# Vision tower with latent attention, a state-space scan and two expert layers

A Trainium2 kernel in raw Bass, and a series of changes to it. Each change is traced through the code, then its result is given.

The kernel carries 592 tokens of width 256 through attention, a sorted expert layer, a selective scan and a second expert layer, with the residual in `h`. Each engine runs its own instruction stream, and explicit semaphores order the streams: a transfer adds 16 when its data has landed, and a compute instruction adds 1. In the first expert layer the gpsimd queue scatters token rows into the DRAM buffer `by_expert`, whose rows were first filled with zeros, and loads items of 256 rows into the slots of `xe`. The tensor, scalar and vector engines then run `iters0` trips of transpose, up matmul, Gelu, down matmul and copy into `ysb`, while the sync queue brings in weights and gpsimd stores the results back into `by_expert`. At the end gpsimd gathers the rows into `yg`, and the vector engine adds them to `h` with their gates.

## The inputs

The reference program's inputs, by name, type and shape:

~~~text
x: float32 [16, 3, 96, 96]
L0_tok_W: float32 [256, 768]
L0_tok_b: float32 [256]
L0_tok_cls_token: float32 [1, 1, 256]
L0_tok_pos_embed: float32 [1, 37, 256]
L0_attn_W_kv: float32 [256, 64]
L0_attn_g_kv: float32 [64]
L0_attn_W_kdec: float32 [64, 256]
L0_attn_W_vdec: float32 [64, 256]
L0_attn_W_q: float32 [256, 128]
L0_attn_W_qdec: float32 [128, 256]
L0_attn_W_krope: float32 [256, 512]
L0_attn_W_qrope: float32 [128, 512]
L0_attn_W_o: float32 [256, 256]
L0_ffn_shared_up: float32 [1, 256, 1024]
L0_ffn_shared_down: float32 [1, 1024, 256]
L0_ffn_routed_up: float32 [8, 256, 1024]
L0_ffn_routed_down: float32 [8, 1024, 256]
L0_ffn_router_w: float32 [256, 8]
L1_attn_w_in: float32 [256, 256]
L1_attn_w_x: float32 [256, 96]
L1_attn_w_dt: float32 [64, 256]
L1_attn_b_dt: float32 [256]
L1_attn_A_log: float32 [256, 16]
L1_attn_Dp: float32 [256]
L1_ffn_gate_weight: float32 [64, 256]
L1_ffn_e_bias: float32 [64]
L1_ffn_w1: float32 [64, 128, 256]
L1_ffn_w2: float32 [64, 256, 128]
L1_ffn_w3: float32 [64, 128, 256]
L1_ffn_shared_gate: float32 [256, 256]
L1_ffn_shared_up: float32 [256, 256]
L1_ffn_shared_down: float32 [256, 256]
~~~

## The kernel

This version passes the check below. Parts that the changes do not touch are left out, as marked.

~~~python
from contextlib import ExitStack
import numpy as np
import concourse.bass as bass
from concourse import mybir
F32 = mybir.dt.float32
BF16 = mybir.dt.bfloat16
ALU = mybir.AluOpType
ACT = mybir.ActivationFunctionType
AX = mybir.AxisListType
P = 128
B = 16
T = 37
NT = B * T
NTILE = -(-NT // P)
ROWS = [min(P, NT - P * t) for t in range(NTILE)]
NPAD = NTILE * P
HALF = NT // 2
D = 256
KP = 768 // P
LN_EPS = 1e-5
RMS_EPS = 1e-6
NH, HD, RD = 16, 16, 32
R_KV, R_Q = 64, 128
SCALE = float(HD + RD) ** -0.5
IMGS = 3
GR = IMGS * T
GROUPS = [(g * GR, min(GR, NT - g * GR)) for g in range(-(-NT // GR))]
NG = len(GROUPS)
MASKED = -1e30
SCR_ROPE = 16 * NT + NG * NH * 32 + 4 * NT + 2 * NT + 4 * P
# ... lines 31 to 34 left out
SHARED = SLOTS0
TS = 2 * P
ITEMS0 = (K0 * NT + (E0 - 1) * (TS - 1)) // TS
CHUNKS = -(-NT // TS)
NS = 16
R_DT = 64
DT_MIN, DT_MAX = 0.001, 0.1
E1, F1 = 66, 128
NR1, NGRP, TOPG, TOPK = 64, 8, 4, 8
CAP = 256
SCALE1 = 2.5
SLOTS1 = 3
NI = 72
W1C = 2 * 2 * F1 + D
REMOVED = -3e38
def vit_tower(nc, A, out):
    ctx = ExitStack()
    with ctx:
        def sb(name, shape, dt=F32):
            return ctx.enter_context(nc.sbuf_tensor(name, shape, dt))
        def sem(name):
            return ctx.enter_context(nc.semaphore(name))
        PS = ctx.enter_context(nc.psum_tensor("PS", [P, 8, 512], F32))
# ... lines 58 to 67 left out
        upperb = sb("upperb", [P, P], BF16)
        maskb = sb("maskb", [GR, 4, GR], BF16)
        ones64 = sb("ones64", [R_KV, R_KV])
        before = sb("before", [P, 8, 8])
# ... lines 72 to 88 left out
        SCR = 22800
# ... lines 90 to 98 left out
                                    **{c: s for c, s in zip(names[1:], shape[1:])})
                out_.append(v)
                at += n
            assert at <= SCR, at
            return out_
        w0up = sb("w0up", [P, SLOTS0 + 1, 2, F0])
        w0dn = sb("w0dn", [P, SLOTS0 + 1, FT0, D])
        w0flat = w0up[:, :, :, :].rearrange("p s c f -> p (s c f)")
        patches = w0flat[:, 0:KP * NT].rearrange("p (k n) -> p k n", k=KP)
        wtok = w0dn[:, 0, 0:KP, :]
        rowsel = w0dn[0:T + 2, 1, 0:3, :].rearrange("p a b -> p (a b)")[:, 0:NT]
        posb = w0dn[0:T + 2, 2, 0, :]
        (qk, vpad, OT, kvn, qc, wkac, rt) = views(
            (P, (2, 4, 2, NT)), (GR, (NG, NH, 32)), (P, (4, NT)), (R_KV, (NT,)), (P, (NT,)), (R_KV, (4, P)),
            (P, (2, 4, NT)))
        rope_at = SCR_ROPE
        prob = scratch[0:GR, rope_at:rope_at + 3 * 8 * GR].rearrange("p (b h n) -> p b h n", b=3, h=8)
        probT = scratch[0:GR, rope_at + 3 * 8 * GR:rope_at + 5 * 8 * GR].rearrange("p (b h n) -> p b h n", b=2, h=8)
        kv_sb, sq, rms, rrms = (w0flat[0:R_KV, 3072 + k * NT:3072 + (k + 1) * NT] for k in range(4))
        wkar = w0flat[:, 0:1024].rearrange("p (c m n) -> p c m n", c=2, m=4)
        wkbr = w0flat[:, 1024:2048].rearrange("p (c m n) -> p c m n", c=2, m=4)
        wqa = w0flat[:, 2048:2560].rearrange("p (m n) -> p m n", m=4)
        wqb = w0flat[:, 2560:3072].rearrange("p (m n) -> p m n", m=4)
        mx = sb("mx", [GR, NH])
        rsum = sb("rsum", [GR, NH])
        (hT0, xe, xeT, ysb, yg) = views((P, (FT0, NT)), (P, (SLOTS0, 2 * D)), (P, (2, 2, TS)), (P, (2, 2 * D)),
                                        (P, (K0, NTILE, D)))
        by_expert = nc.dram_tensor("by_expert", (ITEMS0 + SLOTS0, 2, P, D), F32, kind="Internal").ap()
        zeros = sb("zeros", [P, D])
        chosen0b = sb("chosen0b", [P, NTILE, 8], BF16)
        nitems = sb("nitems", [P, 8])
        upto_items = sb("upto_items", [P, 8])
        first_slot = sb("first_slot", [P, 8])
        ones8 = sb("ones8", [P, 8])
        slot_of = sb("slot_of", [P, NTILE, 8])
        slots8 = sb("slots8", [P, NTILE, 8])
        slots = sb("slots", [P, K0, NTILE], mybir.dt.uint32)
        gate_k = sb("gate_k", [P, K0, NTILE])
        item_cmp = sb("item_cmp", [1, ITEMS0 + SLOTS0, 8])
        place2 = sb("place2", [1, ITEMS0 // SLOTS0])
        item_e = sb("item_e", [1, ITEMS0 + SLOTS0])
        items = sb("items", [1, ITEMS0 + SLOTS0 + 1], mybir.dt.int32)
        lg0 = sb("lg0", [P, NTILE, 8])
        p0 = sb("p0", [P, NTILE, 8])
# ... lines 143 to 146 left out
        BA = 4
# ... lines 148 to 188 left out
        std_ready = sem("std_ready")
        xn_ready = sem("xn_ready")
        xT_mm = sem("xT_mm")
        xT_lo = sem("xT_lo")
        xT_hi = sem("xT_hi")
        kv_mm, kv_ready, sq_ready, ms_mm, rms_ready, kvn_ready = (
            sem(n) for n in ("kv_mm", "kv_ready", "sq_ready", "ms_mm", "rms_ready", "kvn_ready"))
        qc_mm, qc_ready = sem("qc_mm"), sem("qc_ready")
        rope_mm, rope_read, rope_done = sem("rope_mm"), sem("rope_read"), sem("rope_done")
        v_mm, v_ready, v_ones = sem("v_mm"), sem("v_ready"), sem("v_ones")
        s_mm, s_shift, p_ready = sem("s_mm"), sem("s_shift"), sem("p_ready")
        exp_ready, sums_ready = sem("exp_ready"), sem("sums_ready")
        pt_mm, pt_ready = sem("pt_mm"), sem("pt_ready")
        pv_mm, o_ready, wo_mm = sem("pv_mm"), sem("o_ready"), sem("wo_mm")
        h_attn = sem("h_attn")
        r0_mm, r0_shift, r0_exp = sem("r0_mm"), sem("r0_shift"), sem("r0_exp")
        up_in = [sem(f"up_in{s}") for s in range(SLOTS0 + 1)]
        dn_in = [sem(f"dn_in{s}") for s in range(SLOTS0 + 1)]
        zeros_ready, cleared, chosen0_ready, pos0_mm = (
            sem(n) for n in ("zeros_ready", "cleared", "chosen0_ready", "pos0_mm"))
        items_ready, slots_ready, sorted_out = sem("items_ready"), sem("slots_ready"), sem("sorted_out")
        xe_in = [sem(f"xe_in{s}") for s in range(SLOTS0)]
        y_out = [sem(f"y_out{s}") for s in range(SLOTS0)]
        yg_in = [sem(f"yg_in{t}") for t in range(NTILE)]
        y_all_out = sem("y_all_out")
        xeT_mm, xeT_ready = sem("xeT_mm"), sem("xeT_ready")
        up_mm, gelu_done, y_mm, y_taken = sem("up_mm"), sem("gelu_done"), sem("y_mm"), sem("y_taken")
        u_mm, u_ready, dtl_mm, dtl_ready = sem("u_mm"), sem("u_ready"), sem("dtl_mm"), sem("dtl_ready")
        b_mm, b_ready, c_mm, c_ready = sem("b_mm"), sem("b_ready"), sem("c_mm"), sem("c_ready")
        dt_mm, sp_abs, sp_ln, sp_max = sem("dt_mm"), sem("sp_abs"), sem("sp_ln"), sem("sp_max")
        dt_ready, dtu_ready, a_exp, a_ready = sem("dt_ready"), sem("dtu_ready"), sem("a_exp"), sem("a_ready")
        c3_ready, inp3_ready = sem("c3_ready"), sem("inp3_ready")
        g_mm, inp_ready, ring_ready, du_ready = sem("g_mm"), sem("inp_ready"), sem("ring_ready"), sem("du_ready")
        barA_ready, ib_mm, cb_mm, scanned = sem("barA_ready"), sem("ib_mm"), sem("cb_mm"), sem("scanned")
        hc_ready, hc_used, yscan_mm = sem("hc_ready"), sem("hc_used"), sem("yscan_mm")
        r1_mm, sig_ready, chosen_ready, pos_mm = sem("r1_mm"), sem("sig_ready"), sem("chosen_ready"), sem("pos_mm")
        w1_in = [sem(f"w1_in{s}") for s in range(SLOTS1)]
        count_mm, active_ready, place_mm, onehot_ready, lists_mm, lists_ready = (
# ... lines 227 to 230 left out
        YG = [(0, 1), (2, 3), (4,)]
        @block.sync
        def _(sp):
# ... lines 234 to 241 left out
                              (sinT[:, :], "sinT"), (wvdec[:, :], "wvdec"), (wo[:, :, :], "wo"),
                              (maskb[:, :, :], "maskb"), (identb[:, :], "identb")):
                sp.dma_start(dst, A[name]).then_inc(attn_in, 16)
            sp.wait_ge(embed_mm, NTILE)
            for dst, name in ((wqa, "wqa"), (wqb, "wqb"), (wkar, "wkar"), (wkbr, "wkbr")):
                sp.dma_start(dst, A[name]).then_inc(attn2_in, 16)
            for dst, name in ((rw0[:, :, :], "rw0"), (gw1[:, :, :], "gw1"), (e_bias[:, :], "e_bias"),
                              (before[:, :, :], "before"), (onesb[:, :], "onesb"), (upperb[:, :], "upperb"),
                              (validb[:, :], "validb"), (upto[:, :], "upto"), (place[:, :], "place"),
                              (numbers[:, :], "numbers")):
                sp.dma_start(dst, A[name]).then_inc(route_in, 16)
            for dst, name in ((w_in[:, :, :], "w_in"), (w_x[:, :, :], "w_x"), (w_dt[:, :], "w_dt"),
                              (b_dt[:, :], "b_dt"), (a_log[:, :, :], "a_log"), (d_p[:, :], "d_p"),
                              (sel[:, :, :], "sel")):
                sp.dma_start(dst, A[name]).then_inc(scan_in, 16)
            sp.dma_start(w0dn[:, SHARED], A["w0dn"][0]).then_inc(dn_in[SHARED], 16)
            sp.wait_ge(rope_mm, 8)
            sp.dma_start(w0up[:, SHARED], A["w0up"][0]).then_inc(up_in[SHARED], 16)
            sp.wait_ge(zeros_ready, 1)
            runs = (ITEMS0 + SLOTS0) * 2
            sp.dma_start(by_expert.rearrange("i j p d -> (i j p) d").rearrange("(p r) d -> p r d", r=runs),
                         zeros[:, :].unsqueeze(1).broadcast_to([P, runs, D])).then_inc(cleared, 16)
            for s in range(2):
                sp.dma_start(w1s[:, s, :], A["w1"][NR1 + s]).then_inc(w1_in[s], 16)
            sp.wait_ge(items_ready, 1)
            iters0 = sp.value_load(items[0:1, ITEMS0 + SLOTS0:ITEMS0 + SLOTS0 + 1], min_val=2, max_val=ITEMS0 // SLOTS0)
            for s in range(SLOTS0):
                e = sp.value_load(items[0:1, s:s + 1], min_val=1, max_val=E0 - 1)
                sp.dma_start(w0up[:, s], A["w0up"][e]).then_inc(up_in[s], 16)
                sp.dma_start(w0dn[:, s], A["w0dn"][e]).then_inc(dn_in[s], 16)
            with sp.Fori(0, iters0 - 1) as i:
                for s in range(SLOTS0):
                    e = sp.value_load(items[0:1, bass.ds(i * SLOTS0 + (SLOTS0 + s), 1)], min_val=1, max_val=E0 - 1)
                    sp.wait_ge(up_mm, i * (SLOTS0 * 4) + (FT0 + (s + 1) * 4))
                    sp.dma_start(w0up[:, s], A["w0up"][e]).then_inc(up_in[s], 16)
                    sp.wait_ge(y_mm, i * SLOTS0 + (3 + s + 1))
                    sp.dma_start(w0dn[:, s], A["w0dn"][e]).then_inc(dn_in[s], 16)
            sp.wait_ge(lists_ready, 1)
            iters = sp.value_load(lists[0:1, 2 * NI:2 * NI + 1], min_val=2, max_val=-(-NR1 // SLOTS1))
            for s in range(SLOTS1):
# ... lines 282 to 286 left out
                for s in range(SLOTS1):
                    e = sp.value_load(lists[0:1, bass.ds(i * SLOTS1 + (SLOTS1 + s), 1)], min_val=0, max_val=NR1 - 1)
                    sp.wait_ge(y1_mm, i * (SLOTS1 * 3) + (6 + (s + 1) * 3))
                    sp.dma_start(w1s[:, s, :], A["w1"][e]).then_inc(w1_in[s], 16)
            for t in range(NTILE):
                sp.wait_ge(y1_taken, iters * (3 * SLOTS1) + (6 + t // 2 + 1))
                sp.dma_start(out[t * P:t * P + ROWS[t], :], h[0:ROWS[t], t, :]).then_inc(out_done, 16)
            sp.wait_ge(out_done, 16 * NTILE)
        @block.gpsimd
        def _(pool):
            nc.gpsimd.memset(vpad[:, :, :, HD:32], 0.0).then_inc(v_ones, 1)
            nc.gpsimd.memset(zeros[:, :], 0.0).then_inc(zeros_ready, 1)
            for idx in range(8):
                which, m = idx // 4, idx % 4
                pool.wait_ge(rope_read, idx + 1)
                r = rt[:, idx % 2]
                nc.gpsimd.tensor_tensor(qk[:, which, m, 0, :], r[:, 0, :], r[:, 1, :], ALU.subtract)
                nc.gpsimd.tensor_tensor(qk[:, which, m, 1, :], r[:, 2, :], r[:, 3, :], ALU.add).then_inc(rope_done, 1)
            for u in range(2 * NG):
                rows = GROUPS[u // 2][1]
                x = u % 2
                pool.wait_ge(sums_ready, u + 1)
                nc.gpsimd.tensor_tensor(prob[0:rows, u % 3, :, 0:rows], prob[0:rows, u % 3, :, 0:rows],
                                        rsum[0:rows, 8 * x:8 * x + 8].unsqueeze(2).broadcast_to([rows, 8, rows]),
                                        ALU.mult).then_inc(p_ready, 1)
            rows_by_expert = by_expert.rearrange("i j p d -> (i j p) d")
            pool.wait_ge(items_ready, 1)
            iters0 = pool.value_load(items[0:1, ITEMS0 + SLOTS0:ITEMS0 + SLOTS0 + 1], min_val=2, max_val=ITEMS0 // SLOTS0)
            pool.wait_ge(cleared, 16)
            pool.wait_ge(slots_ready, 1)
            for t in range(NTILE):
                for k in range(K0):
                    nc.gpsimd.indirect_dma_start(
                        rows_by_expert, bass.IndirectOffsetOnAxis(ap=slots[0:ROWS[t], k, t:t + 1], axis=0),
                        xn[0:ROWS[t], t, :], None).then_inc(sorted_out, 16)
            pool.wait_ge(sorted_out, 16 * NTILE * K0)
            for s in range(SLOTS0):
                pool.dma_start(xe[:, s, :].rearrange("p (j d) -> p j d", j=2),
                               by_expert[s].rearrange("j p d -> p j d")).then_inc(xe_in[s], 16)
            with pool.Fori(0, iters0) as i:
                for s in range(SLOTS0):
                    pool.wait_ge(xeT_mm, i * SLOTS0 + (s + 1))
                    pool.dma_start(xe[:, s, :].rearrange("p (j d) -> p j d", j=2),
                                   by_expert[i * SLOTS0 + (SLOTS0 + s)].rearrange("j p d -> p j d")).then_inc(xe_in[s], 16)
                    pool.wait_ge(y_taken, i * SLOTS0 + (6 + s + 1))
                    pool.dma_start(by_expert[i * SLOTS0 + s].rearrange("j p d -> p j d"),
                                   ysb[:, s, :].rearrange("p (j d) -> p j d", j=2)).then_inc(y_out[s], 16)
            for s in range(SLOTS0):
                pool.wait_ge(xe_in[s], iters0 * 16 + 16)
            for s in range(SLOTS0):
                pool.wait_ge(y_out[s], iters0 * 16)
            pool.sem_inc(y_all_out, 1)
            pool.wait_ge(y_all_out, 1)
            for t in range(NTILE):
                for k in range(K0):
                    nc.gpsimd.indirect_dma_start(
                        yg[0:ROWS[t], k, t, :], None, rows_by_expert,
                        bass.IndirectOffsetOnAxis(ap=slots[0:ROWS[t], k, t:t + 1], axis=0)).then_inc(yg_in[t], 16)
        @block.scalar
        def _(act):
            steps = [0]
            def link(ins):
                steps[0] += 1
                ins.then_inc(act_step, 1)
                act.wait_ge(act_step, steps[0])
            def layernorm(l):
                act.wait_ge(var_ready, l + 1)
                nc.scalar.activation(std[:, :], mv[:, :, 1], ACT.Sqrt, bias=LN_EPS).then_inc(std_ready, 1)
                act.wait_ge(xT_mm, l + 1)
                nc.scalar.copy(xT[:, 1, :], PS[:, 2:4, :].rearrange("p b n -> p (b n)")[:, 0:NPAD]).then_inc(xT_hi, 1)
# ... lines 357 to 365 left out
            for i in range(NG // 2):
                act.wait_ge(v_mm, i + 1)
                rows = GR if i < NG // 2 - 1 else None
                if rows:
                    nc.scalar.copy(vpad[:, 2 * i:2 * i + 2, :, 0:HD],
                                   PS[0:GR, 4 + i, :].rearrange("p (g h d) -> p g h d", g=2, h=NH)).then_inc(v_ready, 1)
                else:
                    last = GROUPS[-1][1]
                    nc.scalar.copy(vpad[:, 2 * i, :, 0:HD],
                                   PS[0:GR, 4 + i, 0:D].rearrange("p (h d) -> p h d", h=NH))
                    nc.scalar.copy(vpad[0:last, 2 * i + 1, :, 0:HD],
                                   PS[0:last, 4 + i, D:2 * D].rearrange("p (h d) -> p h d", h=NH)).then_inc(v_ready, 1)
            def exps(u):
                rows = GROUPS[u // 2][1]
                p = prob[0:rows, u % 3, :, 0:rows]
                act.wait_ge(s_shift, u + 1)
                nc.scalar.activation(p, p, ACT.Exp, scale=SCALE).then_inc(exp_ready, 1)
# ... lines 383 to 385 left out
            for kind, unit in SCHEDULE:
                g, x = divmod(unit, 2)
                c0, rows = GROUPS[g]
                if kind == "P":
                    if unit >= 2:
                        act.wait_ge(pv_mm, unit - 1)
                    for q in range(2):
                        k = 2 * unit + q
                        act.wait_ge(pt_mm, k + 1)
                        nc.scalar.copy(probT[0:rows, x, 4 * q:4 * q + 4, 0:rows],
                                       PS[0:rows, 4 + k % 3, 0:4 * GR].rearrange("p (c n) -> p c n", c=4)[:, :, 0:rows]).then_inc(pt_ready, 1)
                elif kind == "S":
                    exps(unit)
                elif kind == "V" and x:
                    act.wait_ge(pv_mm, unit + 1)
                    nc.scalar.copy(OT[:, :, c0:c0 + rows],
                                   PS[:, 7, 0:4 * GR].rearrange("p (m n) -> p m n", m=4)[:, :, 0:rows]).then_inc(o_ready, 1)
            layernorm(1)
            act.wait_ge(r0_shift, 1)
# ... lines 405 to 410 left out
            act.wait_ge(items_ready, 1)
            iters0 = act.value_load(items[0:1, ITEMS0 + SLOTS0:ITEMS0 + SLOTS0 + 1], min_val=2, max_val=ITEMS0 // SLOTS0)
            with act.Fori(0, iters0) as i:
                for s in range(SLOTS0):
                    for z in range(4):
                        act.wait_ge(up_mm, i * (SLOTS0 * 4) + (FT0 + s * 4 + z + 1))
                        nc.scalar.activation(hT0[:, 2 * z:2 * z + 2, s * TS:(s + 1) * TS],
                                             PS[:, z, :].rearrange("p (f n) -> p f n", f=2), ACT.Gelu).then_inc(gelu_done, 1)
            layernorm(2)
# ... lines 420 to 450 left out
            def silu_of(x):
                for n in range(2):
                    act.wait_ge(gu_mm, x * 2 + (n + 1))
                    nc.scalar.activation(silu_g[:, n, :], PS[:, 2 * n, 0:HALF], ACT.Silu).then_inc(silu_ready, 1)
# ... lines 455 to 462 left out
        def _(dve):
            steps = [0]
            def step(ins):
                steps[0] += 1
                ins.then_inc(dve_step, 1)
            def settle():
                dve.wait_ge(dve_step, steps[0])
            def link(ins):
                step(ins)
                settle()
# ... lines 473 to 486 left out
            def rank_of(score):
                sj = score.unsqueeze(2).broadcast_to([P, NTILE, 8, 8])
                se = score.unsqueeze(3).broadcast_to([P, NTILE, 8, 8])
                step(nc.vector.tensor_tensor(cmp_gt[:, :, :, :], sj, se, ALU.is_gt))
                link(nc.vector.tensor_tensor(cmp_eq[:, :, :, :], sj, se, ALU.is_equal))
                link(nc.vector.tensor_tensor(cmp_eq[:, :, :, :].rearrange("p t e j -> p t (e j)"),
                                             cmp_eq[:, :, :, :].rearrange("p t e j -> p t (e j)"),
                                             before[:, :, :].rearrange("p e j -> p (e j)").unsqueeze(1).broadcast_to([P, NTILE, 64]),
                                             ALU.mult))
                link(nc.vector.tensor_tensor(cmp_gt[:, :, :, :], cmp_gt[:, :, :, :], cmp_eq[:, :, :, :], ALU.add))
                link(nc.vector.tensor_reduce(rank[:, :, :], cmp_gt[:, :, :, :], AX.X, ALU.add))
# ... lines 498 to 514 left out
            def table(tab):
                return tab[:, :].unsqueeze(1).broadcast_to([P, 8, T])
            for idx in range(8):
                b0 = 4 * (idx % 2)
# ... lines 519 to 527 left out
            def shift_scores(u):
                g, x = divmod(u, 2)
                rows = GROUPS[g][1]
                m8 = mx[0:rows, 8 * x:8 * x + 8].rearrange("p (j m) -> p j m", j=2)
                S = PS[0:rows, 2 * x:2 * x + 2, 0:4 * GR].rearrange("p j (m n) -> p j m n", m=4)[:, :, :, 0:rows]
                dve.wait_ge(s_mm, u + 1)
                link(nc.vector.tensor_reduce(m8, S, AX.X, ALU.max))
                if u >= 3:
                    dve.wait_ge(pt_mm, 2 * (u - 3) + 2)
                nc.vector.tensor_tensor(prob[0:rows, u % 3, :, 0:rows].rearrange("p (j m) n -> p j m n", j=2), S,
                                        m8.unsqueeze(3).broadcast_to([rows, 2, 4, rows]), ALU.subtract).then_inc(s_shift, 1)
            def sums(u):
                rows = GROUPS[u // 2][1]
                rs = rsum[0:rows, 8 * (u % 2):8 * (u % 2) + 8]
                dve.wait_ge(exp_ready, u + 1)
                if u >= 2:
                    dve.wait_ge(p_ready, u - 1)
                link(nc.vector.tensor_reduce(rs, prob[0:rows, u % 3, :, 0:rows], AX.X, ALU.add))
                nc.vector.reciprocal(rs, rs).then_inc(sums_ready, 1)
# ... lines 547 to 558 left out
            def over_e(v, n=8):
                return v[:, :].unsqueeze(2).broadcast_to([P, NTILE, n])
            link(nc.vector.tensor_reduce(r5[:, :], logits, AX.X, ALU.max))
            nc.vector.tensor_tensor(lg0[:, :, :], logits, over_e(r5), ALU.subtract).then_inc(r0_shift, 1)
# ... lines 563 to 568 left out
            nc.vector.scalar_tensor_tensor(chosen0b[:, :, :], rank[:, :, :], float(K0), over_e(validb), ALU.is_lt,
                                           ALU.mult).then_inc(chosen0_ready, 1)
            for tiles in YG:
                a, b = tiles[0], tiles[-1] + 1
                nc.vector.tensor_tensor(h[:, a:b, :], h[:, a:b, :], xn[:, a:b, :], ALU.add).then_inc(y_taken, 1)
            step(nc.vector.memset(ones8[:, :], 1.0))
            dve.wait_ge(pos0_mm, 1)
            earlier0 = PS[:, 7, 64:64 + NTILE * 8].rearrange("p (t e) -> p t e", t=NTILE)
            tokens_of = PS[:, 7, 112:120]
            link(nc.vector.tensor_scalar(nitems[:, :], tokens_of, 0.0, None, ALU.is_gt))
            for k in range(1, CHUNKS):
                link(nc.vector.scalar_tensor_tensor(nitems[:, :], tokens_of, float(k * TS), nitems[:, :], ALU.is_gt, ALU.add))
            link(nc.vector.tensor_tensor_scan(upto_items[:, :], ones8[:, :], nitems[:, :], 0.0, ALU.mult, ALU.add))
            step(nc.vector.tensor_tensor(item_cmp[:, :, :],
                                         upto_items[0:1, :].unsqueeze(1).broadcast_to([1, ITEMS0 + SLOTS0, 8]),
                                         place[0:1, 0:ITEMS0 + SLOTS0].unsqueeze(2).broadcast_to([1, ITEMS0 + SLOTS0, 8]),
                                         ALU.is_lt))
            step(nc.vector.tensor_scalar(place2[:, :], place[0:1, 0:ITEMS0].rearrange("p (i s) -> p i s", s=SLOTS0)[:, :, 0],
                                         upto_items[0:1, 7:8], None, ALU.is_le))
            link(nc.vector.tensor_tensor(first_slot[:, :], upto_items[:, :], nitems[:, :], ALU.subtract))
            step(nc.vector.tensor_reduce(item_e[:, :], item_cmp[:, :, :], AX.X, ALU.add))
            step(nc.vector.tensor_scalar(first_slot[:, :], first_slot[:, :], float(TS), 1.0, ALU.mult, ALU.add))
            link(nc.vector.tensor_reduce(counts[:, 0:1], place2[:, :], AX.X, ALU.add))
            link(nc.vector.tensor_scalar(items[:, 0:ITEMS0 + SLOTS0], item_e[:, :], float(E0 - 2), 1.0, ALU.min, ALU.add))
            nc.vector.tensor_scalar(items[:, ITEMS0 + SLOTS0:ITEMS0 + SLOTS0 + 1], counts[:, 0:1], 2.0, None,
                                    ALU.max).then_inc(items_ready, 1)
            link(nc.vector.tensor_tensor(slot_of[:, :, :], earlier0,
                                         first_slot[:, :].unsqueeze(1).broadcast_to([P, NTILE, 8]), ALU.add))
            link(nc.vector.tensor_tensor(slot_of[:, :, :], slot_of[:, :, :], chosen0b[:, :, :], ALU.mult))
            for t in range(NTILE):
# ... lines 599 to 602 left out
            for k in range(K0):
                link(nc.vector.tensor_tensor(rank[:, :, :], slot_of[:, :, :],
                                             slots8[:, :, k:k + 1].broadcast_to([P, NTILE, 8]), ALU.is_equal))
                link(nc.vector.tensor_tensor(rank[:, :, :], rank[:, :, :], p0[:, :, :], ALU.mult))
                link(nc.vector.tensor_reduce(gate_k[:, k, :], rank[:, :, :], AX.X, ALU.add))
            dve.wait_ge(y_taken, 3)
            for grp, tiles in enumerate(YG):
                dve.wait_ge(y_mm, grp + 1)
                for t in tiles:
                    last = nc.vector.tensor_tensor(h[0:ROWS[t], t, :], PS[0:ROWS[t], 4 + grp, (t % 2) * D:(t % 2 + 1) * D],
                                                   h[0:ROWS[t], t, :], ALU.add)
                last.then_inc(y_taken, 1)
            iters0 = dve.value_load(items[0:1, ITEMS0 + SLOTS0:ITEMS0 + SLOTS0 + 1], min_val=2, max_val=ITEMS0 // SLOTS0)
            dve.wait_ge(xeT_mm, 1)
            nc.vector.tensor_copy(xeT[:, 0].rearrange("p c n -> p (c n)"), PS[:, 7, :]).then_inc(xeT_ready, 1)
            with dve.Fori(0, iters0) as i:
                for s in range(SLOTS0):
                    dve.wait_ge(xeT_mm, i * SLOTS0 + (s + 2))
                    nc.vector.tensor_copy(xeT[:, 1 - s].rearrange("p c n -> p (c n)"), PS[:, 7, :]).then_inc(xeT_ready, 1)
                    dve.wait_ge(y_out[s], i * 16)
                    dve.wait_ge(y_mm, i * SLOTS0 + (3 + s + 1))
                    nc.vector.tensor_copy(ysb[:, s, :], PS[:, 4 + s, :]).then_inc(y_taken, 1)
            dve.wait_ge(y_taken, 6)
            for t in range(NTILE):
                dve.wait_ge(yg_in[t], 16 * K0)
                for k in range(K0):
                    link(nc.vector.scalar_tensor_tensor(h[0:ROWS[t], t, :], yg[0:ROWS[t], k, t, :],
                                                        gate_k[0:ROWS[t], k, t:t + 1], h[0:ROWS[t], t, :],
                                                        ALU.mult, ALU.add))
            layernorm(2)
            dve.wait_ge(a_exp, 1)
            nc.vector.tensor_scalar(a_neg[:, :, :], a_neg[:, :, :], -1.0, None, ALU.mult).then_inc(a_ready, 1)
            nc.vector.memset(barA.rearrange("p r (b t) -> p r b t", b=B)[:, :, :, 0:1], 0.0).then_inc(ring_ready, 1)
            def split3(parts, x):
                link(nc.vector.tensor_copy(parts[0:NS, :], x))
                link(nc.vector.tensor_tensor(rest[:, 0, :], x, parts[0:NS, :], ALU.subtract))
                link(nc.vector.tensor_copy(parts[32:32 + NS, :], rest[:, 0, :]))
                link(nc.vector.tensor_copy(mid_b[:, :], rest[:, 0, :]))
                link(nc.vector.tensor_tensor(rest[:, 1, :], rest[:, 0, :], mid_b[:, :], ALU.subtract))
                return nc.vector.tensor_copy(parts[64:64 + NS, :], rest[:, 1, :])
# ... lines 643 to 667 left out
            IB = PS[:, 3:5, :].rearrange("p b n -> p (b n)")[:, 0:NT]
            CB = PS[:, 5:7, :].rearrange("p b n -> p (b n)")[:, 0:NT]
# ... lines 670 to 690 left out
            def hidden(x):
                for n in range(2):
                    dve.wait_ge(silu_ready, x * 2 + (n + 1))
                    nc.vector.tensor_tensor(hT1[:, n * HALF:(n + 1) * HALF], silu_g[:, n, :], PS[:, 2 * n + 1, 0:HALF],
                                            ALU.mult).then_inc(hT_ready, 1)
            def add_output(x, gate):
                for grp, tiles in enumerate(YG):
                    dve.wait_ge(y1_mm, x * 3 + (grp + 1))
                    dve.wait_ge(y1_taken, x * 3 + (grp + 1))
                    for t in tiles:
                        y = PS[0:ROWS[t], 4 + grp, (t % 2) * D:(t % 2 + 1) * D]
                        if gate is None:
                            last = nc.vector.tensor_tensor(h[0:ROWS[t], t, :], y, h[0:ROWS[t], t, :], ALU.add)
                        else:
                            last = nc.vector.scalar_tensor_tensor(h[0:ROWS[t], t, :], y, gate(t), h[0:ROWS[t], t, :],
                                                                  ALU.mult, ALU.add)
                    last.then_inc(y1_taken, 1)
# ... lines 708 to 711 left out
            link(nc.vector.tensor_tensor(sfc[:, :, :], scores[:, :, :],
                                         e_bias[:, :].unsqueeze(1).broadcast_to([P, NTILE, NR1]), ALU.add))
            for t in range(NTILE):
                for g in range(NGRP):
# ... lines 716 to 721 left out
            link(nc.vector.tensor_tensor(tmp[:, :, :].rearrange("p t (g e) -> p (t g) e", g=NGRP),
                                         sfc[:, :, :].rearrange("p t (g e) -> p (t g) e", g=NGRP),
                                         gscore[:, :, :].rearrange("p t g -> p (t g)").unsqueeze(2).broadcast_to([P, NTILE * NGRP, 8]),
                                         ALU.mult))
            for t in range(NTILE):
# ... lines 727 to 767 left out
        def _(pe):
            mm = nc.tensor.matmul
            def transpose_xn(l):
                if l == 0:
                    pe.wait_ge(ident_in, 16)
                for t in range(NTILE):
                    pe.wait_ge(xn_ready, NTILE * l + t + 1)
                    for c in range(2):
                        last = nc.tensor.transpose(PS[:, 2 * c + t // 4, (t % 4) * P:(t % 4 + 1) * P],
                                                   xn[:, t, c * P:(c + 1) * P], ident[:, :])
                last.then_inc(xT_mm, 1)
                pe.wait_ge(xT_lo, l + 1)
                pe.wait_ge(xT_hi, l + 1)
            def half(n):
                return slice(n * HALF, (n + 1) * HALF)
# ... lines 783 to 831 left out
            def scores_of(u):
# ... lines 833 to 836 left out
                for j in (2 * x, 2 * x + 1):
                    S = PS[0:rows, j, 0:4 * GR].rearrange("p (m n) -> p m n", m=4)
# ... lines 839 to 846 left out
            def transpose_p(u):
                rows = GROUPS[u // 2][1]
                pe.wait_ge(p_ready, u + 1)
                for q in range(2):
                    k = 2 * u + q
                    if k >= 3:
                        pe.wait_ge(pt_ready, k - 2)
                    for y in range(4):
                        last = nc.tensor.transpose(PS[0:rows, 4 + k % 3, y * GR:y * GR + rows], prob[0:rows, u % 3, 4 * q + y, 0:rows],
                                                   ident[0:rows, 0:rows])
                    last.then_inc(pt_mm, 1)
            def times_v(u):
                g, x = divmod(u, 2)
                rows = GROUPS[g][1]
                if x == 0 and g:
                    pe.wait_ge(o_ready, g)
                pe.wait_ge(pt_ready, 2 * u + 2)
                for y in range(8):
                    j, m = 2 * x + y // 4, y % 4
                    last = mm(PS[32 * j:32 * j + 32, 7, m * GR:m * GR + rows], vpad[0:rows, g, 4 * m + j, :],
                              probT[0:rows, x, y, 0:rows], start=True, stop=True)
                last.then_inc(pv_mm, 1)
# ... lines 869 to 886 left out
            for f in range(FT0):
# ... lines 888 to 895 left out
                if f == FT0 // 2:
                    pe.wait_ge(chosen0_ready, 1)
                    for t in range(NTILE):
                        for e in range(t):
                            mm(PS[:, 7, 64 + 8 * t:72 + 8 * t], onesb[:, :], chosen0b[:, e, :], start=e == 0, stop=False)
                        mm(PS[:, 7, 64 + 8 * t:72 + 8 * t], upperb[:, :], chosen0b[:, t, :], start=t == 0, stop=True)
                    for t in range(NTILE):
                        last = mm(PS[:, 7, 112:120], onesb[:, :], chosen0b[:, t, :], start=t == 0, stop=t == NTILE - 1)
                    last.then_inc(pos0_mm, 1)
            pe.wait_ge(dn_in[SHARED], 16)
            for grp, tiles in enumerate(YG):
                pe.wait_ge(y_taken, grp + 1)
                for t in tiles:
                    for f in range(FT0):
                        if t == 0:
                            pe.wait_ge(gelu_done, f + 1)
                        last = mm(PS[0:ROWS[t], 4 + grp, (t % 2) * D:(t % 2 + 1) * D],
                                  hT0[:, f, t * P:t * P + ROWS[t]], w0dn[:, SHARED, f, :], start=f == 0, stop=f == FT0 - 1)
                last.then_inc(y_mm, 1)
            def transpose_item(s):
                for j in range(2):
                    for c in range(2):
                        last = nc.tensor.transpose(PS[:, 7, c * TS + j * P:c * TS + (j + 1) * P],
                                                   xe[:, s, j * D + c * P:j * D + (c + 1) * P], ident[:, :])
                last.then_inc(xeT_mm, 1)
            pe.wait_ge(items_ready, 1)
            iters0 = pe.value_load(items[0:1, ITEMS0 + SLOTS0:ITEMS0 + SLOTS0 + 1], min_val=2, max_val=ITEMS0 // SLOTS0)
            pe.wait_ge(xe_in[0], 16)
            transpose_item(0)
            with pe.Fori(0, iters0) as i:
                for s in range(SLOTS0):
                    pe.wait_ge(up_in[s], i * 16 + 16)
                    pe.wait_ge(xeT_ready, i * SLOTS0 + (s + 1))
                    for z in range(4):
                        for f in (2 * z, 2 * z + 1):
                            for c in range(2):
                                last = mm(PS[:, z, (f % 2) * TS:(f % 2 + 1) * TS], w0up[:, s, c, f * P:(f + 1) * P],
                                          xeT[:, s, c, :], start=c == 0, stop=c == 1)
                        last.then_inc(up_mm, 1)
# ... lines 935 to 938 left out
                    for j in range(2):
                        for f in range(FT0):
                            if j == 0 and f % 2 == 0:
                                pe.wait_ge(gelu_done, i * (SLOTS0 * 4) + (FT0 + s * 4 + f // 2 + 1))
                            last = mm(PS[:, 4 + s, j * D:(j + 1) * D], hT0[:, f, s * TS + j * P:s * TS + (j + 1) * P],
                                      w0dn[:, s, f, :], start=f == 0, stop=f == FT0 - 1)
                    last.then_inc(y_mm, 1)
# ... lines 946 to 953 left out
            def project(bank, rows, w, done):
                for n in range(2):
                    for k in range(2):
                        last = mm(PS[0:rows, bank + n, 0:HALF], w_x[:, k, w:w + rows], u[:, k, half(n)], start=k == 0, stop=k == 1)
                last.then_inc(done, 1)
# ... lines 959 to 976 left out
            def add_to_y(src, c):
                for t in range(NTILE):
                    last = mm(PS[0:ROWS[t], t // 2, (t % 2) * D + c * P:(t % 2) * D + (c + 1) * P],
                              src[:, t * P:t * P + ROWS[t]], ident[:, :], start=False, stop=False, skip_group_check=True)
                return last
            def broadcast(bank, row, n, done):
                mm(PS[:, bank, 0:512], sel[:, n, :], row[:, 0:512], start=True, stop=True)
                mm(PS[:, bank + 1, 0:NT - 512], sel[:, n, :], row[:, 512:NT], start=True, stop=True).then_inc(done, 1)
# ... lines 985 to 1009 left out
            def expert_up(s, x):
                for n in range(2):
                    for j in range(2):
                        for c in range(2):
                            w = (2 * j + c) * F1
                            last = mm(PS[:, 2 * n + j, 0:HALF], w1s[:, s, w:w + F1], xT[:, c, half(n)], start=c == 0, stop=c == 1)
                    last.then_inc(gu_mm, 1)
            def expert_down(s, x):
                for grp, tiles in enumerate(YG):
                    pe.wait_ge(hT_ready, x * 2 + (1 if grp == 0 else 2))
                    pe.wait_ge(y1_taken, x * 3 + (grp + 1))
                    for t in tiles:
                        last = mm(PS[0:ROWS[t], 4 + grp, (t % 2) * D:(t % 2 + 1) * D],
                                  hT1[:, t * P:t * P + ROWS[t]], w1s[:, s, 4 * F1:4 * F1 + D], start=True, stop=True)
                    last.then_inc(y1_mm, 1)
# ... lines 1025 to 1052 left out
SCHEDULE = []
# ... lines 1054 to 1088 left out
def rows_first(w, k=P):
    return w.reshape(w.shape[0] // k, k, w.shape[1]).transpose(1, 0, 2)
def head_quads(w, width, parts):
    o = np.zeros((w.shape[0], 4, 4, 32), w.dtype)
    w4 = w.reshape(w.shape[0], 4, 4, width)
    for (a, b), at in parts:
        o[:, :, :, at:at + b - a] = w4[:, :, :, a:b]
    return o.reshape(w.shape[0], 4, 128)
def kernel(**inputs):
    import concourse.bacc as bacc
    from concourse.bass_utils import run_bass_kernel_spmd
    I = {k: np.asarray(v) for k, v in inputs.items()}
# ... lines 1101 to 1140 left out
    def gated(w):
        return w.transpose(0, 2, 1).reshape(E1, 2, P, F1).transpose(0, 2, 1, 3).reshape(E1, P, 2 * F1)
# ... lines 1143 to 1146 left out
    for name, v in a.items():
        v = np.ascontiguousarray(v)
        arrays[f"in_{name}"] = v
        aps[name] = nc.dram_tensor(f"in_{name}", v.shape, mybir.dt.from_np(v.dtype), kind="ExternalInput").ap()
    out = nc.dram_tensor("out_0", (NT, D), F32, kind="ExternalOutput").ap()
# ... lines 1152 to 1155 left out
~~~

## The check

Each version is built for the chip and then run in the instruction-level simulator with its race detector on. The run must end, and the outputs must be finite and agree with the reference within bounds. A version can fail by a data race (a PSUM bank conflict among them), a semaphore race, a deadlock, NaN or inf, wrong values, a read of memory that it has not written, or a refusal by the build. The simulator fills memory that was never written with NaN and refuses most reads of bytes that still belong to an earlier tile.

## Change 1, to the kernel above

~~~diff
--- before.py
+++ after.py
@@ -257,10 +257,6 @@
             sp.dma_start(w0dn[:, SHARED], A["w0dn"][0]).then_inc(dn_in[SHARED], 16)
             sp.wait_ge(rope_mm, 8)
             sp.dma_start(w0up[:, SHARED], A["w0up"][0]).then_inc(up_in[SHARED], 16)
-            sp.wait_ge(zeros_ready, 1)
-            runs = (ITEMS0 + SLOTS0) * 2
-            sp.dma_start(by_expert.rearrange("i j p d -> (i j p) d").rearrange("(p r) d -> p r d", r=runs),
-                         zeros[:, :].unsqueeze(1).broadcast_to([P, runs, D])).then_inc(cleared, 16)
             for s in range(2):
                 sp.dma_start(w1s[:, s, :], A["w1"][NR1 + s]).then_inc(w1_in[s], 16)
             sp.wait_ge(items_ready, 1)
@@ -302,6 +298,12 @@
                 r = rt[:, idx % 2]
                 nc.gpsimd.tensor_tensor(qk[:, which, m, 0, :], r[:, 0, :], r[:, 1, :], ALU.subtract)
                 nc.gpsimd.tensor_tensor(qk[:, which, m, 1, :], r[:, 2, :], r[:, 3, :], ALU.add).then_inc(rope_done, 1)
+            pool.wait_ge(zeros_ready, 1)
+            rows_by_expert = by_expert.rearrange("i j p d -> (i j p) d")
+            part = (ITEMS0 + SLOTS0) * TS // SLOTS0
+            for s in range(SLOTS0):
+                pool.dma_start(rows_by_expert[s * part:(s + 1) * part].rearrange("(p r) d -> p r d", p=P),
+                               zeros[:, :].unsqueeze(1).broadcast_to([P, part // P, D])).then_inc(y_out[s], 16)
             for u in range(2 * NG):
                 rows = GROUPS[u // 2][1]
                 x = u % 2
@@ -309,10 +311,10 @@
                 nc.gpsimd.tensor_tensor(prob[0:rows, u % 3, :, 0:rows], prob[0:rows, u % 3, :, 0:rows],
                                         rsum[0:rows, 8 * x:8 * x + 8].unsqueeze(2).broadcast_to([rows, 8, rows]),
                                         ALU.mult).then_inc(p_ready, 1)
-            rows_by_expert = by_expert.rearrange("i j p d -> (i j p) d")
             pool.wait_ge(items_ready, 1)
             iters0 = pool.value_load(items[0:1, ITEMS0 + SLOTS0:ITEMS0 + SLOTS0 + 1], min_val=2, max_val=ITEMS0 // SLOTS0)
-            pool.wait_ge(cleared, 16)
+            for s in range(SLOTS0):
+                pool.wait_ge(y_out[s], 16)
             pool.wait_ge(slots_ready, 1)
             for t in range(NTILE):
                 for k in range(K0):
@@ -334,7 +336,7 @@
             for s in range(SLOTS0):
                 pool.wait_ge(xe_in[s], iters0 * 16 + 16)
             for s in range(SLOTS0):
-                pool.wait_ge(y_out[s], iters0 * 16)
+                pool.wait_ge(y_out[s], iters0 * 16 + 16)
             pool.sem_inc(y_all_out, 1)
             pool.wait_ge(y_all_out, 1)
             for t in range(NTILE):
@@ -619,7 +621,7 @@
                 for s in range(SLOTS0):
                     dve.wait_ge(xeT_mm, i * SLOTS0 + (s + 2))
                     nc.vector.tensor_copy(xeT[:, 1 - s].rearrange("p c n -> p (c n)"), PS[:, 7, :]).then_inc(xeT_ready, 1)
-                    dve.wait_ge(y_out[s], i * 16)
+                    dve.wait_ge(y_out[s], i * 16 + 16)
                     dve.wait_ge(y_mm, i * SLOTS0 + (3 + s + 1))
                     nc.vector.tensor_copy(ysb[:, s, :], PS[:, 4 + s, :]).then_inc(y_taken, 1)
             dve.wait_ge(y_taken, 6)
~~~

The zero fill of `by_expert` moves from one transfer on the sync queue to `SLOTS0` transfers on the gpsimd queue that signal `y_out[s]` instead of `cleared`, and the waits on `y_out[s]` change by 16. Two things are to be checked: whether the `SLOTS0` fills together cover every row of `by_expert` and land before the scatter, and whether every wait on `y_out[s]` counts the fill's 16.

`ysb` has two slots indexed by `s`, and `w0dn` has `SLOTS0 + 1` slots of which slot 2 is used, so `SLOTS0` is 2. `by_expert` has `(ITEMS0 + SLOTS0) * 256` rows and `part` is exactly half of them, a multiple of 128, so the slices for `s` = 0 and 1 meet and end at the last row. `pool.wait_ge(zeros_ready, 1)` puts the memset of `zeros` ahead of both transfers. Before the scatter the queue waits for 16 on each `y_out[s]`. It has issued only the fill on that semaphore by then, and the Trainium skill's page "DMA: Bandwidth & Descriptors" says the full 16 means all data landed.

In trip `i` the vector engine asks for `i * 16 + 16`, which is the fill plus `i` stores. Store `i` waits for the `y_taken` that follows this copy, so it cannot contribute. The preceding store has therefore left `ysb[:, s, :]`. After the loop each `y_out[s]` reaches `iters0 * 16 + 16`, exactly what the last gpsimd wait asks. Every wait includes the fill.

Verdict: it passes the check.

Result: the version passed the check.

## Change 2, to the kernel above

~~~diff
--- before.py
+++ after.py
@@ -334,7 +334,7 @@
             for s in range(SLOTS0):
                 pool.wait_ge(xe_in[s], iters0 * 16 + 16)
             for s in range(SLOTS0):
-                pool.wait_ge(y_out[s], iters0 * 16)
+                pool.wait_ge(y_out[s], iters0 * 16 + 16)
             pool.sem_inc(y_all_out, 1)
             pool.wait_ge(y_all_out, 1)
             for t in range(NTILE):
~~~

The gpsimd queue's last wait on each `y_out[s]`, ahead of `y_all_out`, now asks for `iters0 * 16 + 16` in place of `iters0 * 16`. Two things are to be checked: whether the increments that `y_out[s]` receives by then add up to the new threshold, and whether the gathers into `yg` are still issued so that the vector engine's waits on `yg_in[t]` are met.

The store from `ysb[:, s, :]` carries `.then_inc(y_out[s], 16)` and stands once per `s` inside `with pool.Fori(0, iters0) as i:`. After the loop each `y_out[s]` has received `iters0 * 16`. The zero fill of `by_expert` runs on the sync queue and signals `cleared`, so it adds nothing here. With `iters0` at its minimum of 2 the count stops at 32 while the wait asks for 48. For any trip count the threshold lies 16 above what the stores supply, so the gpsimd queue stops at `pool.wait_ge(y_out[s], iters0 * 16 + 16)` with `s` = 0.

The gathers into `yg` stand behind that wait on the same queue, after `y_all_out`, and each adds 16 to `yg_in[t]`. None is issued. The vector engine completes its own `iters0` trips, passes `dve.wait_ge(y_taken, 6)` and parks at `dve.wait_ge(yg_in[t], 16 * K0)` with `t` = 0. `layernorm(2)` follows on that queue, so the later layers never get their input. Gpsimd waits for a store that its finished loop will not issue, and the vector engine waits for gpsimd: a deadlock.

Verdict: it deadlocks.

Result: the version deadlocked.

~~~text
DeadlockException: Deadlock detected!
simulate(): machine quiescent with 39 timeline(s) still parked — deadlock:
  core 0 I-1283: parked on SemWait { wait: SyncWait { sync_type: semaphore, id: 166, ant_name: Some("yg_in0"), wait_mode: sem_ge_imm, wait_value: Some(32), wait_reg: None }, receive_overhead_ns: 7 }
  core 0 I-1285: parked on DeviceAcquire { device: Engine { engine: DVE, component: WAIT_STAGE }, role: OTHER, parts: DeviceParts { mask: 65535, mode: 0 } }
  core 0 I-1287: parked on DeviceAcquire { device: Engine { engine: DVE, component: WAIT_STAGE }, role: OTHER, parts: DeviceParts { mask: 65535, mode: 0 } }
  core 0 I-216: parked on SemWait { wait: SyncWait { sync_type: semaphore, id: 219, ant_name: Some("lists_ready"), wait_mode: sem_ge_imm, wait_value: Some(1), wait_reg: None }, receive_overhead_ns: 0 }
[cut]
~~~

## Change 3, to the kernel above

~~~diff
--- before.py
+++ after.py
@@ -114,6 +114,8 @@
         rope_at = SCR_ROPE
         prob = scratch[0:GR, rope_at:rope_at + 3 * 8 * GR].rearrange("p (b h n) -> p b h n", b=3, h=8)
         probT = scratch[0:GR, rope_at + 3 * 8 * GR:rope_at + 5 * 8 * GR].rearrange("p (b h n) -> p b h n", b=2, h=8)
+        keys = [v[:, 0:8 * 4 * GR].rearrange("p (m j n) -> p m j n", m=8, j=4)
+                for v in (w0dn[:, 0:2].rearrange("p s f d -> p (s f d)"), w0flat)]
         kv_sb, sq, rms, rrms = (w0flat[0:R_KV, 3072 + k * NT:3072 + (k + 1) * NT] for k in range(4))
         wkar = w0flat[:, 0:1024].rearrange("p (c m n) -> p c m n", c=2, m=4)
         wkbr = w0flat[:, 1024:2048].rearrange("p (c m n) -> p c m n", c=2, m=4)
@@ -257,10 +259,6 @@
             sp.dma_start(w0dn[:, SHARED], A["w0dn"][0]).then_inc(dn_in[SHARED], 16)
             sp.wait_ge(rope_mm, 8)
             sp.dma_start(w0up[:, SHARED], A["w0up"][0]).then_inc(up_in[SHARED], 16)
-            sp.wait_ge(zeros_ready, 1)
-            runs = (ITEMS0 + SLOTS0) * 2
-            sp.dma_start(by_expert.rearrange("i j p d -> (i j p) d").rearrange("(p r) d -> p r d", r=runs),
-                         zeros[:, :].unsqueeze(1).broadcast_to([P, runs, D])).then_inc(cleared, 16)
             for s in range(2):
                 sp.dma_start(w1s[:, s, :], A["w1"][NR1 + s]).then_inc(w1_in[s], 16)
             sp.wait_ge(items_ready, 1)
~~~

Two views named `keys` are defined over `w0dn` and `w0flat`, and the sync queue loses its wait on `zeros_ready` and its transfer of `zeros` into `by_expert`, which signalled `cleared`. Two things are to be checked: whether every row of `by_expert` that is loaded into `xe` has been written, and whether the gpsimd queue's wait for `cleared` at 16 can be met.

The loads into `xe` take whole items of 256 rows from `by_expert`. The scatter writes `K0 * 592` rows, and `first_slot` gives each expert a start of a multiple of `TS` plus 1. `slots8` has 8 columns, so `K0` is at most 8 and `K0 * 592` is not a multiple of 256. Some item therefore keeps rows that no token fills, and the deleted transfer of `zeros` was what wrote them. Loading them would read unwritten memory, but the loads stand behind an earlier wait on the gpsimd queue.

That wait is `pool.wait_ge(cleared, 16)`, ahead of the scatter. The deleted transfer carried `.then_inc(cleared, 16)`, so the count stays at 0 and gpsimd stops there. No load raises `xe_in[0]`, and the tensor engine parks at `pe.wait_ge(xe_in[0], 16)`. Without its loop, `up_mm` does not reach the `FT0 + 1` that the scalar engine's loop asks for first, nor the sync queue's `FT0 + 4`; the vector engine parks at `dve.wait_ge(xeT_mm, 1)`. The diff gives the `keys` views no instruction, so they release nothing. Every queue waits on gpsimd, and gpsimd waits on a transfer that is gone.

Verdict: it deadlocks.

Result: the version deadlocked.

~~~text
DeadlockException: Deadlock detected!
simulate(): machine quiescent with 15 timeline(s) still parked — deadlock:
  The program has branches, so an instruction said to be still to come may never run.
  Core 0: PL is stuck at I-430 (EventSemaphore, just before kernel.py:317): cleared (Sem156) is 0 and must be >= 16. Nothing found on this core adds to it.
  Core 0: SP is stuck at I-3498 (FusedRegOps, just before kernel.py:274): up_mm (Sem174) is 8 and must be >= 12. PE I-2807 (Matmult, kernel.py:930) would add 1, but comes 11 instructions after I-2785, where PE is stuck; 7 more instructions would add to it.
  Core 0: ACT is stuck at I-703 (Activation, kernel.py:415): up_mm (Sem174) is 8 and must be >= 9. PE I-2807 (Matmult, kernel.py:930) would add 1, but comes 11 instructions after I-2785, where PE is stuck; 7 more instructions would add to it.
[cut]
~~~
